# A change to a kernel

A Trainium2 kernel in raw Bass for eight cores. Each change is traced through the code before it is run; then its result is given, and at the end why.

## The inputs

From the reference program:

~~~python
kernel_name = 'mk_seq_postln_d1_jaxref_1024_518ee9'
def setup_inputs(seed: int = 0):
    np.random.seed(seed)
    _w = jnp.asarray
    def _L0_attn_setup():
        import jax, jax.numpy as jnp
        import numpy as np
        GAMMA = 0.9
        SCALE_BASE = 512.0
        def _xpos(x, downscale=False):
            B, L, D = x.shape
            half = D // 2
            scale_vec = (jnp.arange(0, D, 2, dtype=jnp.float32) + 0.4 * D) / (1.4 * D)
            power = jnp.arange(L, dtype=jnp.float32) / SCALE_BASE
            scale = scale_vec[None, :] ** power[:, None]
            if downscale:
                scale = 1.0 / scale
            inv_freq = 1.0 / 10000.0 ** (jnp.arange(half, dtype=jnp.float32) / half)
            sinusoid = jnp.arange(L, dtype=jnp.float32)[:, None] * inv_freq[None, :]
            sin = jnp.repeat(jnp.sin(sinusoid) * scale, 2, axis=-1)
            cos = jnp.repeat(jnp.cos(sinusoid) * scale, 2, axis=-1)
            x_even = x[..., 0::2]
            x_odd = x[..., 1::2]
            rot = jnp.stack((-x_odd, x_even), axis=-1).reshape(x.shape)
            return x * cos + rot * sin
        def _get_D(seq_len):
            n = jnp.arange(seq_len, dtype=jnp.float32)[:, None]
            m = jnp.arange(seq_len, dtype=jnp.float32)[None, :]
            D = GAMMA ** jnp.abs(n - m)
            return D
        key = jax.random.key(seed)
        k1, k2, k3, k4 = jax.random.split(key, 4)
        B, L, H, Dh = (8, 2048, 1024, 1024)
        X = jax.random.normal(k1, (B, L, H), dtype=jnp.float32)
        W_Q = jax.random.normal(k2, (H, Dh), dtype=jnp.float32) / H
        W_K = jax.random.normal(k3, (H, Dh), dtype=jnp.float32) / H
        W_V = jax.random.normal(k4, (H, Dh), dtype=jnp.float32) / H
        return {'X': X, 'W_Q': W_Q, 'W_K': W_K, 'W_V': W_V}
    _L0_attn_in = _L0_attn_setup()
    def _L0_ffn_setup():
        import jax, jax.numpy as jnp
        import numpy as np
        D_MODEL = 1024
        D_FF = 4096
        NUM_EXPERTS = 8
        TOP_K = 2
        BATCH = 4
        SEQ = 2048
        key = jax.random.key(seed)
        ks = jax.random.split(key, 8)
        s = 0.02
        x = jax.random.normal(ks[0], (BATCH, SEQ, D_MODEL), dtype=jnp.float32)
        router_w = jax.random.normal(ks[1], (D_MODEL, NUM_EXPERTS), dtype=jnp.float32) * s
        router_b = jnp.zeros((NUM_EXPERTS,), dtype=jnp.float32)
        W1 = jax.random.normal(ks[2], (NUM_EXPERTS, D_MODEL, D_FF), dtype=jnp.float32) * s
        b1 = jnp.zeros((NUM_EXPERTS, D_FF), dtype=jnp.float32)
        W2 = jax.random.normal(ks[3], (NUM_EXPERTS, D_FF, D_MODEL), dtype=jnp.float32) * s
        b2 = jnp.zeros((NUM_EXPERTS, D_MODEL), dtype=jnp.float32)
        return {'x': x, 'router_w': router_w, 'router_b': router_b, 'W1': W1, 'b1': b1, 'W2': W2, 'b2': b2}
    _L0_ffn_in = _L0_ffn_setup()
    _d = {
        "L0_attn_X": _L0_attn_in["X"],
        "L0_attn_W_Q": _L0_attn_in["W_Q"],
        "L0_attn_W_K": _L0_attn_in["W_K"],
        "L0_attn_W_V": _L0_attn_in["W_V"],
        "L0_ffn_router_w": _L0_ffn_in["router_w"],
        "L0_ffn_router_b": _L0_ffn_in["router_b"],
        "L0_ffn_W1": _L0_ffn_in["W1"],
        "L0_ffn_b1": _L0_ffn_in["b1"],
        "L0_ffn_W2": _L0_ffn_in["W2"],
        "L0_ffn_b2": _L0_ffn_in["b2"],
    }
    _x0 = _d["L0_attn_X"]
    _d["L0_attn_X"] = jax.random.normal(jax.random.fold_in(jax.random.key(seed), 1), (8, 4096, 1024), dtype=_x0.dtype)
    del _x0
    return _d
~~~

## The kernel

This version passes the check below. Parts that the changes do not touch are left out, as marked.

~~~python
import contextlib
import itertools
import numpy as np
import ml_dtypes
import concourse.bass as bass
import concourse.mybir as mybir
from concourse.bass_utils import run_bass_kernel_spmd
F32 = mybir.dt.float32
BF16 = mybir.dt.bfloat16
I32 = mybir.dt.int32
U32 = mybir.dt.uint32
AF = mybir.ActivationFunctionType
ALU = mybir.AluOpType
AX = mybir.AxisListType.X
L = 4096
D = 1024
DC = 8
TC = 32
NQ = 32
DFF = 4096
FC = 32
NE = 8
BAND = 384
GW = 2 * BAND + 128
TT = 256
NTILE = 2 * L // TT + NE - 1
SEG = L
NSLOT = NE * SEG + TT
FAR = 1048576.0
K_IOTA, K_THR, K_TILE, K_BASE, K_COL, K_TOK, K_ONE = 0, 8, 23, 62, 70, 72, 104
K_ALL = 112
GAMMA = 0.9
EPS = 1e-5
# ... lines 34 to 51 left out
    part = np.arange(128, dtype=np.float32)[:, None]
# ... lines 53 to 61 left out
def win_chunks(t):
    return max(0, t - BAND // 128), min(TC, t + 1 + BAND // 128)
class Steps:
    def __init__(self):
        self.n = 0
    def up(self):
        self.n += 1
        return self.n
def build():
    nc = bass.Bass("TRN2", target_bir_lowering=False)
    xt = nc.dram_tensor("xt", [D, L], F32, kind="ExternalInput").ap()
    xtok = nc.dram_tensor("xtok", [L, D], F32, kind="ExternalInput").ap()
    wq_d = nc.dram_tensor("wq", [128, DC * D], F32, kind="ExternalInput").ap()
    wk_d = nc.dram_tensor("wk", [4 * 128, 2048], F32, kind="ExternalInput").ap()
    wv_d = nc.dram_tensor("wv", [2 * 128, 4096], F32, kind="ExternalInput").ap()
    cq_d = nc.dram_tensor("cq", [512, L], F32, kind="ExternalInput").ap()
    sq_d = nc.dram_tensor("sq", [512, L], F32, kind="ExternalInput").ap()
    ck_d = nc.dram_tensor("ck", [512, L], F32, kind="ExternalInput").ap()
    sk_d = nc.dram_tensor("sk", [512, L], F32, kind="ExternalInput").ap()
    g_d = nc.dram_tensor("gband", [128, GW], F32, kind="ExternalInput").ap()
    sm_d = nc.dram_tensor("small", [128, 384], BF16, kind="ExternalInput").ap()
    k_d = nc.dram_tensor("consts", [128, K_ALL], F32, kind="ExternalInput").ap()
    empty_d = nc.dram_tensor("empty", [NSLOT, 4], I32, kind="ExternalInput").ap()
    rw_d = nc.dram_tensor("rw", [D, NE], F32, kind="ExternalInput").ap()
    rbb_d = nc.dram_tensor("rbb", [128, NE], F32, kind="ExternalInput").ap()
    wa_d = [nc.dram_tensor(f"wa{j}", [NE * 128, 2048], F32, kind="ExternalInput").ap() for j in range(4)]
    wf_d = [None] + [nc.dram_tensor(f"wf{j}", [NE * 128, 8192], F32, kind="ExternalInput").ap() for j in range(1, 8)]
    b1_d = nc.dram_tensor("b1", [NE * 128, FC], F32, kind="ExternalInput").ap()
    b2_d = nc.dram_tensor("b2", [NE, D], F32, kind="ExternalInput").ap()
    out_d = nc.dram_tensor("out", [L, D], F32, kind="ExternalOutput").ap()
    wb_d = nc.dram_tensor("wb", [NE * 128, 8192], BF16, kind="Internal").ap()
    x2k_d = nc.dram_tensor("x2k_s", [L, D], BF16, kind="Internal").ap()
    slot_d = nc.dram_tensor("slot_s", [NSLOT, 4], I32, kind="Internal").ap()
    SB_BASE = 18432
    SB_LIMIT = 229376 - 256
    class Bump:
        def __init__(self, base):
            self.off = base
        def sb(self, name, shape, dtype):
            self.off = (self.off + 31) & ~31
            t = nc.alloc_sbuf_tensor_at(name, shape, dtype, offset=self.off)
            self.off += int(np.prod(shape[1:])) * (2 if dtype == BF16 else 4)
            assert self.off <= SB_LIMIT, (name, self.off)
            return t
    P = Bump(SB_BASE)
# ... lines 107 to 140 left out
    wix_s = P.sb("wix_s", [128, NTILE], I32)
# ... lines 142 to 147 left out
    A = Bump(persist_end)
# ... lines 149 to 151 left out
    Z = Bump(kv_end)
# ... lines 153 to 160 left out
    Z = Bump(kv_end)
# ... lines 162 to 172 left out
    rsc_s = Z.sb("rsc_s", [128, 1024], F32)
    pb_s = Z.sb("pb_s", [128, GW], BF16)
    pt_s = Z.sb("pt_s", [128, 7 * 128], BF16)
    g_s = Z.sb("g_s", [128, GW], F32)
    xr_s = [Z.sb(f"xr{i}", [128, D], F32) for i in range(2)]
    Z = Bump(persist_end)
    w2_s = [Z.sb(f"w2g{g}", [128, 8192], BF16) for g in range(4)]
    w1_s = [Z.sb(f"w1g{g}", [128, 8192], BF16) for g in range(4)]
    assert Z.off == kv_end
    xg_s = [Z.sb(f"xg{i}", [128, 2 * D], BF16) for i in range(3)]
    ag_s = Z.sb("ag_s", [128, 2 * D], F32)
    h_s = Z.sb("h_s", [128, FC * TT], BF16)
    xT_s = [Z.sb(f"xT{i}", [128, DC * TT], BF16) for i in range(2)]
    b2_s = Z.sb("b2_s", [128, D], F32)
    yv_s = Z.sb("yv_s", [128, 2 * D], F32)
    on_s = Z.sb("on_s", [128, 2 * D], F32)
    psA = nc.alloc_psum_tensor("psA", [128, 1024], F32)
    psA2 = nc.alloc_psum_tensor("psA2", [128, 1024], F32)
    psB = nc.alloc_psum_tensor("psB", [128, 1024], F32)
    psT = nc.alloc_psum_tensor("psT", [128, 1024], BF16)
    psC = nc.alloc_psum_tensor("psC", [128, 512], F32)
    stack = contextlib.ExitStack()
    sem = lambda name: stack.enter_context(nc.semaphore(name))
    with stack:
# ... lines 197 to 248 left out
        zero_done = sem("zero_done")
        wb_wr = sem("wb_wr")
        sl_ld = [sem(f"sl_ld{i}") for i in range(5)]
        xg_ld = [sem(f"xg_ld{i}") for i in range(3)]
        b1_ld = [sem(f"b1_ld{i}") for i in range(2)]
        b2_ld = sem("b2_ld")
        wa_ld = [sem(f"wa_ld{k}") for k in range(4)]
        w1_ld = [sem(f"w1_ld{g}") for g in range(4)]
        w2_ld = [sem(f"w2_ld{g}") for g in range(4)]
        ag_ld = sem("ag_ld")
        xT_ps = sem("xT_ps")
        xT_cp = sem("xT_cp")
        h_ps = sem("h_ps")
        h_done = sem("h_done")
        y_ps = sem("y_ps")
        w2_half = sem("w2_half")
        ab_done = sem("ab_done")
        yv_done = sem("yv_done")
# ... lines 267 to 271 left out
        def kv_order(tb):
            idx = range(4 * tb, 4 * tb + 4)
            if tb in (0, 7):
                return [("k", i) for i in idx] + [("v", i) for i in idx]
            return [(kind, i) for i in idx for kind in ("k", "v")]
        def sp_kv(e):
            for idx in range(32):
# ... lines 279 to 282 left out
                if idx == 0:
                    e.wait_ge(xsl_ld[0], 16)
                e.dma_start(out=cs_s[sl][:, 0:512], in_=ck_d[row, col]).then_inc(cs_ld[sl], 16)
                e.dma_start(out=cs_s[sl][:, 512:1024], in_=sk_d[row, col]).then_inc(cs_ld[sl], 16)
                if idx == 8:
                    e.dma_start(out=sm_s[:], in_=sm_d).then_inc(pre_ld, 16)
# ... lines 289 to 291 left out
        def sp_turns(e, t):
            sl = t % 2
            tok = slice(t * 128, (t + 1) * 128)
            if t >= 2:
                e.wait_ge(q_rot, 2 * (t - 1))
            e.dma_start(out=cqs_s[sl][:].rearrange("p (c n) -> p c n", n=128),
                        in_=cq_d.rearrange("(c p) n -> p c n", p=128)[:, :, tok]).then_inc(cqs_ld[sl], 16)
            e.dma_start(out=sqs_s[sl][:].rearrange("p (c n) -> p c n", n=128),
                        in_=sq_d.rearrange("(c p) n -> p c n", p=128)[:, :, tok]).then_inc(cqs_ld[sl], 16)
        def sp_rows(e, t):
            if t >= 2:
                e.wait_ge(v1_add, t - 1)
            e.dma_start(out=xr_s[t % 2][:], in_=xtok[t * 128:(t + 1) * 128, :]).then_inc(xr_ld[t % 2], 16)
# ... lines 305 to 325 left out
        def _(e):
            sp_kv(e)
            sp_attention(e)
            e.wait_ge(out_wr, 32 * NTILE)
        def pool_slab(e, tb):
            if tb >= 2:
                e.wait_ge(v_ps, 4 * (tb - 1))
                e.wait_ge(k_ps, 8 * (tb - 1))
            e.dma_start(out=xsl_s[tb % 2][:].rearrange("p (c n) -> p c n", n=512),
                        in_=xt.rearrange("(c p) n -> p c n", p=128)[:, :, tb * 512:(tb + 1) * 512]
                        ).then_inc(xsl_ld[tb % 2], 16)
        def pool_kv(e):
            pool_slab(e, 0)
            for i in range(4):
                e.dma_start(out=wk_s[i][:], in_=wk_d[i * 128:(i + 1) * 128, :]).then_inc(wk_ld[i], 16)
            for i in range(2):
                e.dma_start(out=wv_s[i][:], in_=wv_d[i * 128:(i + 1) * 128, :]).then_inc(wv_ld[i], 16)
            pool_slab(e, 1)
            e.dma_start(out=rwb_s[:].rearrange("p (c e) -> p c e", e=NE),
                        in_=rw_d.rearrange("(c p) e -> p c e", p=128)).then_inc(rw_ld, 16)
            for tb in range(2, 8):
                pool_slab(e, tb)
        bound = {}
        def pool_tile_load(e, t):
            if t >= 2:
                e.wait_ge(q_ps, t - 1)
            e.dma_start(out=xq_s[t % 2][:].rearrange("p (c n) -> p c n", n=128),
                        in_=xt.rearrange("(c p) n -> p c n", p=128)[:, :, t * 128:(t + 1) * 128]
                        ).then_inc(xq_ld[t % 2], 16)
        def pool_scatter(e, u):
            sl = u % 4
            e.wait_ge(si_done, u + 1)
            e.wait_ge(pay_done, u + 1)
            if u == 0:
                e.wait_ge(empty_wr, 16)
            for k in range(2):
                e.indirect_dma_start(slot_d, bass.IndirectOffsetOnAxis(si_s[sl][:, k:k + 1], 0),
                                     pay_s[sl][:, 4 * k:4 * k + 4], None).then_inc(slot_wr[sl], 16)
        def pool_attention(e):
# ... lines 365 to 370 left out
            for t in range(NQ + 3):
                if t + 2 < NQ:
                    pool_tile_load(e, t + 2)
                if t >= 3:
                    pool_scatter(e, t - 3)
                if t < NQ:
                    rows, part = slice(t // 4 * 128, (t // 4 + 1) * 128), slice(t % 4 * 2048, (t % 4 + 1) * 2048)
                    e.dma_start(out=wb_d[rows, part], in_=wf_d[7][rows, part]).then_inc(wb_wr, 16)
                for g in range(3):
                    k = t - (8 * g + 12)
                    if 0 <= k < 4:
                        e.wait_ge(pv_ps, 8 * g + 11)
                        part = slice(k * 2048, (k + 1) * 2048)
                        if g == 0:
                            e.dma_start(out=w1_s[0][:, part], in_=wa_d[k][0:128, :]).then_inc(wa_ld[k], 16)
                        else:
                            e.dma_start(out=w1_s[g][:, part], in_=wf_d[g][0:128, part]).then_inc(w1_ld[g], 16)
                if t == NQ - 1:
                    e.wait_ge(q_ps, NQ)
                    for i in range(3):
                        z = e.memset(xg_s[i][:], 0.0)
                    z.then_inc(zero_done, 1)
                    e.wait_ge(s_ps, 4 * NQ)
                    for g in range(2):
                        e.dma_start(out=w2_s[g][:], in_=wf_d[4 + g][0:128, :]).then_inc(w2_ld[g], 16)
        def pool_slots(e, i):
            if i >= 5:
                e.wait_ge(out_wr, 32 * (i - 4))
            for h in range(2):
                at = slix0_s[:, h:h + 1] if i == 0 else slix_s[:, 2 * i + h:2 * i + h + 1]
                e.indirect_dma_start(sl_s[i % 5][:, 4 * h:4 * h + 4], None, slot_d,
                                     bass.IndirectOffsetOnAxis(at, 0)
                                     ).then_inc(sl_ld[i % 5], 16)
        def pool_tokens(e, i):
            e.wait_ge(sl_ld[i % 5], 32 * (i // 5 + 1))
            if i >= 3:
                e.wait_ge(xT_ps, 2 * (i - 2))
                e.wait_ge(ag_fill, 2 * (i - 2))
            for h in range(2):
                e.indirect_dma_start(xg_s[i % 3][:, h * D:(h + 1) * D], None, x2k_d,
                                     bass.IndirectOffsetOnAxis(sl_s[i % 5][:, 4 * h:4 * h + 1], 0),
                                     bounds_check=bound["token"], oob_is_err=False).then_inc(xg_ld[i % 3], 16)
        def pool_first_bias(e, i):
            if i >= 2:
                e.wait_ge(h_done, FC * (i - 1))
            e.indirect_dma_start(b1_s[i % 2][:], None, b1_d, bass.IndirectOffsetOnAxis(bix_s[:, i:i + 1], 0),
                                 bounds_check=bound["weight"], oob_is_err=False).then_inc(b1_ld[i % 2], 16)
        def pool_second_bias(e, i):
            if i >= 1:
                e.wait_ge(ab_done, 2 * i)
            e.indirect_dma_start(b2_s[:], None, b2_d, bass.IndirectOffsetOnAxis(eix_s[:, i:i + 1], 0),
                                 bounds_check=bound["expert"], oob_is_err=False).then_inc(b2_ld, 16)
        def pool_w1_quarter(e, i, k):
            e.wait_ge(h_ps, 16 * (i - 1) + k + 1)
            e.indirect_dma_start(w1_s[0][:, k * 2048:(k + 1) * 2048], None, wa_d[k],
                                 bass.IndirectOffsetOnAxis(wix_s[:, i:i + 1], 0),
                                 bounds_check=bound["weight"], oob_is_err=False).then_inc(wa_ld[k], 16)
        def pool_w1(e, i, g):
            e.wait_ge(h_ps, 16 * (i - 1) + 4 * g + 4)
            e.indirect_dma_start(w1_s[g][:], None, wf_d[g], bass.IndirectOffsetOnAxis(wix_s[:, i:i + 1], 0),
                                 bounds_check=bound["weight"], oob_is_err=False).then_inc(w1_ld[g], 16)
        def pool_w2(e, i, g):
            if g % 2 == 0:
                e.wait_ge(w2_half, 2 * (i - 1) + g // 2 + 1)
            else:
                e.wait_ge(y_ps, 4 * (i - 1) + g + 1)
            w = wf_d[4 + g] if g < 3 else wb_d
            e.indirect_dma_start(w2_s[g][:], None, w, bass.IndirectOffsetOnAxis(wix_s[:, i:i + 1], 0),
                                 bounds_check=bound["weight"], oob_is_err=False).then_inc(w2_ld[g], 16)
        def pool_rows_out(e, i, h):
            e.wait_ge(out_done, 2 * i + h + 1)
            e.indirect_dma_start(out_d, bass.IndirectOffsetOnAxis(sl_s[i % 5][:, 4 * h:4 * h + 1], 0),
                                 on_s[:, h * D:(h + 1) * D], None,
                                 bounds_check=bound["token"], oob_is_err=False).then_inc(out_wr, 16)
        def pool_sums_in(e, i):
            if i >= 1:
                e.wait_ge(out_wr, 32 * i)
            for h in range(2):
                e.wait_ge(ag_fill, 2 * i + h + 1)
                e.indirect_dma_start(ag_s[:, h * D:(h + 1) * D], None, out_d,
                                     bass.IndirectOffsetOnAxis(sl_s[i % 5][:, 4 * h + 2:4 * h + 3], 0),
                                     bounds_check=bound["token"], oob_is_err=False).then_inc(ag_ld, 16)
        def pool_experts(e):
            e.wait_ge(slix0_done, 2)
# ... lines 455 to 460 left out
            bound["weight"] = e.to_reg(NE * 128 - 1)
            bound["expert"] = e.to_reg(NE - 1)
            pool_slots(e, 0)
            pool_tokens(e, 0)
            e.wait_ge(slix_done, 2)
            pool_slots(e, 1)
            e.wait_ge(map_done, 3)
            pool_first_bias(e, 0)
            pool_tokens(e, 1)
            pool_slots(e, 2)
            e.wait_ge(pv_ps, NQ)
            e.dma_start(out=w1_s[3][:], in_=wf_d[3][0:128, :]).then_inc(w1_ld[3], 16)
            e.dma_start(out=w2_s[2][:], in_=wf_d[6][0:128, :]).then_inc(w2_ld[2], 16)
            e.wait_ge(wb_wr, 16 * NQ)
            e.dma_start(out=w2_s[3][:], in_=wb_d[0:128, :]).then_inc(w2_ld[3], 16)
            for i in range(NTILE):
                more = i + 1 < NTILE
                if i >= 1:
                    pool_w2(e, i, 3)
                if i + 2 < NTILE:
                    pool_tokens(e, i + 2)
                if more:
                    pool_first_bias(e, i + 1)
                    for k in range(4):
                        pool_w1_quarter(e, i + 1, k)
                if i >= 1:
                    pool_rows_out(e, i - 1, 0)
                    pool_rows_out(e, i - 1, 1)
                if more:
                    pool_w1(e, i + 1, 1)
                pool_second_bias(e, i)
                pool_sums_in(e, i)
                if more:
                    pool_w1(e, i + 1, 2)
                    pool_w1(e, i + 1, 3)
                if i + 3 < NTILE:
                    pool_slots(e, i + 3)
                if more:
                    for g in range(3):
                        pool_w2(e, i + 1, g)
            pool_rows_out(e, NTILE - 1, 0)
            pool_rows_out(e, NTILE - 1, 1)
        @block.gpsimd
        def _(e):
            pool_kv(e)
            pool_attention(e)
            pool_experts(e)
# ... lines 508 to 536 left out
        def pe_kv(e):
            for tb in range(8):
                e.wait_ge(xsl_ld[tb % 2], 16 * (tb // 2 + 1))
                for kind, idx in kv_order(tb):
                    if kind == "k":
                        pe_key(e, idx)
                    else:
                        pe_value(e, idx)
# ... lines 545 to 560 left out
        def pe_probs_transpose(e, t):
            lo, hi = win_chunks(t)
            e.wait_ge(pb_done, t + 1)
            if t == 0:
                e.wait_ge(pre_ld, 48)
            if t >= 2:
                e.wait_ge(x2t_cp, t - 1 if t < NQ - 1 else NQ - 1)
            for i in range(hi - lo):
                tr = e.transpose(psT[:, i * 128:(i + 1) * 128], pb_s[:, i * 128:(i + 1) * 128], id_s)
            tr.then_inc(pt_ps, 1)
        def pe_pv(e, t):
            lo, hi = win_chunks(t)
            e.wait_ge(q_free, min(t + 3, NQ))
            e.wait_ge(pt_cp, t + 1)
            for i in range(hi - lo):
                for nb in range(2):
                    mm = e.matmul(psB[:, nb * 512:(nb + 1) * 512], pt_s[:, i * 128:(i + 1) * 128],
                                  v_s[lo + i][:, nb * 512:(nb + 1) * 512],
                                  start=(i == 0), stop=(i == hi - lo - 1))
            mm.then_inc(pv_ps, 1)
# ... lines 581 to 597 left out
        def pe_x2_transpose(e, t):
            e.wait_ge(x2k_done, t + 1)
            e.wait_ge(pt_cp, min(t + 2, NQ) if t != NQ - 2 else NQ - 1)
            for c in range(DC):
                tr = e.transpose(psT[:, c * 128:(c + 1) * 128], x2k_t[t % 2][:, c * 128:(c + 1) * 128], id_s)
            tr.then_inc(x2_ps, 1)
        def pe_rank(e, u):
            e.wait_ge(oh_done, u + 1)
            e.wait_ge(lg_up, u + 1)
            if u >= 1:
                e.wait_ge(base_up, u)
            e.matmul(psC[:, 8:16], below_s, ohb_s[u % 4][:], start=True, stop=True)
            e.matmul(psC[:, 16:24], every_s, ohb_s[u % 4][:], start=True, stop=True).then_inc(rank_ps, 1)
        def pe_router(e, u):
            e.wait_ge(x2t_cp, u + 1)
            if u == 0:
                e.wait_ge(rw_ld, 16)
            if u >= 1:
                e.wait_ge(base_up, u)
            for di in range(DC):
                mm = e.matmul(psC[:, 0:NE], x2t_t[u % 2][:, di * 128:(di + 1) * 128],
                              rwb_s[:, di * NE:(di + 1) * NE], start=(di == 0), stop=(di == DC - 1))
            mm.then_inc(r_ps, 1)
# ... lines 621 to 648 left out
        def pe_tokens(e, i, h):
            e.wait_ge(xg_ld[i % 3], 32 * (i // 3 + 1))
            e.wait_ge(x2t_cp, NQ)
            if 2 * i + h >= 1:
                e.wait_ge(xT_cp, 2 * i + h)
            for c in range(DC):
                tr = e.transpose(psT[:, c * 128:(c + 1) * 128],
                                 xg_s[i % 3][:, h * D + c * 128:h * D + (c + 1) * 128], id_s)
            tr.then_inc(xT_ps, 1)
        def pe_first(e, i, g):
            if g >= 1:
                e.wait_ge(w1_ld[g], 16 * (i + 1) + (48 if g < 3 else 0))
            for k in range(4):
                if g == 0:
                    e.wait_ge(wa_ld[k], 16 * (i + 1))
                n = 16 * i + 4 * g + k
                ps = psA if n % 4 < 2 else psA2
                if n >= 4:
                    e.wait_ge(h_done, 2 * (n - 3))
                for b in range(2):
                    for di in range(DC):
                        mm = e.matmul(ps[:, (n % 2) * 512 + b * TT:(n % 2) * 512 + (b + 1) * TT],
                                      w1_s[g][:, k * 2048 + di * 256 + b * 128:k * 2048 + di * 256 + (b + 1) * 128],
                                      xT_s[i % 2][:, di * TT:(di + 1) * TT],
                                      start=(di == 0), stop=(di == DC - 1))
                mm.then_inc(h_ps, 1)
        def pe_second(e, i, nb, kh, h):
            c, g = 4 * i + 2 * nb + h, 2 * nb + kh
            if kh == 0 and c >= 2:
                e.wait_ge(yv_done, c - 1)
            if h == 0:
                e.wait_ge(w2_ld[g], 16 * (i + 1))
            for fc in range(16 * kh, 16 * kh + 16):
                if nb == 0 and h == 0:
                    e.wait_ge(h_done, FC * i + fc + 1)
                mm = e.matmul(psB[:, h * 512:(h + 1) * 512],
                              h_s[:, fc * TT + h * 128:fc * TT + (h + 1) * 128],
                              w2_s[g][:, (fc % 16) * 512:(fc % 16 + 1) * 512],
                              start=(fc == 0), stop=(fc == FC - 1))
            if kh == 1:
                mm.then_inc(y_ps, 1)
            elif h == 1:
                mm.then_inc(w2_half, 1)
        def pe_experts(e):
            e.wait_ge(exp_done, 4 * NQ)
# ... lines 694 to 707 left out
        def _(e):
            pe_kv(e)
            pe_attention(e)
            pe_experts(e)
        v = Steps()
        def dve_value(e, idx):
            ps = psA2 if idx % 2 == 0 else psB
            e.wait_ge(v_ps, idx + 1)
            e.tensor_copy(v_s[idx][:], ps[:]).then_inc(v_cp, 1)
        def dve_key(e, idx):
# ... lines 718 to 729 left out
            e.wait_ge(dve, v.up())
            e.tensor_sub(kt_s[pr][:, col], t1, t2).then_inc(k_rot, 1)
            e.wait_ge(k_rot, 2 * idx + 1)
            e.tensor_mul(t1, ko, Ct).then_inc(dve, 1)
            v.up()
            e.tensor_mul(t2, ke, St).then_inc(dve, 1)
            e.wait_ge(dve, v.up())
            e.tensor_add(kt_s[pr + 4][:, col], t1, t2).then_inc(k_rot, 1)
        def dve_kv(e):
            for tb in range(8):
                order = kv_order(tb)
                if tb in (0, 7):
                    order = [order[i] for i in (0, 1, 2, 4, 3, 5, 6, 7)]
                else:
                    order = [order[i ^ 1] for i in range(8)]
                for kind, idx in order:
                    if kind == "k":
                        dve_key(e, idx)
                    else:
                        dve_value(e, idx)
# ... lines 750 to 789 left out
        def dve_ln1(e, t):
            e.wait_ge(pv_ps, t + 1)
            e.wait_ge(xr_ld[t % 2], 16 * (t // 2 + 1))
            if t >= 1:
                e.wait_ge(x2k_done, t)
            e.tensor_add(v1_s[:], psB[:], xr_s[t % 2][:]).then_inc(v1_add, 1)
            e.wait_ge(v1_add, t + 1)
            dve_norm(e, v1_s[:], t, -0.5)
        def dve_max(e, t, q):
            ps = psA if q % 2 == 0 else psA2
            e.wait_ge(s_ps, 4 * t + q + 1)
            if t >= 1 and q == 0:
                e.wait_ge(eq_done, t)
            e.reduce_max(mq_s[:, q:q + 1], ps[:], axis=AX, negate=True).then_inc(m_done, 1)
        def dve_least(e, t):
            a, b, mn = s1_s[:, 0:1], s1_s[:, 1:2], s1_s[:, 2:3]
            e.wait_ge(m_done, 4 * t + 4)
            e.tensor_tensor(a, mq_s[:, 0:1], mq_s[:, 1:2], ALU.min).then_inc(dve, 1)
            v.up()
            e.tensor_tensor(b, mq_s[:, 2:3], mq_s[:, 3:4], ALU.min).then_inc(dve, 1)
            e.wait_ge(dve, v.up())
            e.tensor_tensor(mn, a, b, ALU.min).then_inc(dve, 1)
            e.wait_ge(dve, v.up())
            e.tensor_scalar(dq_s[:], mq_s[:], -1.0, mn, op0=ALU.mult, op1=ALU.add).then_inc(dq_done, 1)
        def dve_probs(e, t):
# ... lines 815 to 817 left out
            e.wait_ge(dve, v.up())
            e.reduce_sum(zz, t4, axis=AX).then_inc(dve, 1)
            e.wait_ge(dve, v.up())
            e.reciprocal(rz, zz).then_inc(dve, 1)
# ... lines 822 to 837 left out
        def dve_choose(e, u):
# ... lines 839 to 844 left out
            if u == 0:
                e.wait_ge(pre_ld, 48)
            e.tensor_add(lg_s[:], psC[:, 0:NE], rbb_s[:]).then_inc(lg_up, 1)
            e.wait_ge(lg_up, u + 1)
            e.max(mx_s[:], lg_s[:]).then_inc(dve, 1)
# ... lines 850 to 886 left out
        def dve_place(e, u):
# ... lines 888 to 900 left out
            e.wait_ge(dve, v.n)
            e.reduce_sum(rk_s[:], pr_s[:].rearrange("p (k x) -> p k x", x=8), axis=AX).then_inc(dve, 1)
            e.wait_ge(dve, v.up())
            if u >= 4:
                e.wait_ge(slot_wr[sl], 32 * (u // 4))
            e.tensor_copy(si_s[sl][:], rk_s[:]).then_inc(si_done, 1)
        def dve_map(e):
# ... lines 908 to 914 left out
            e.wait_ge(dve, v.up())
            e.reduce_sum(n_s[:], gt_s[:, 0:120].rearrange("p (x k) -> p x k", k=15), axis=AX).then_inc(dve, 1)
            e.wait_ge(dve, v.up())
            e.tensor_scalar(nt_s[:], n_s[:], 1.0, None, op0=ALU.add).then_inc(dve, 1)
# ... lines 919 to 925 left out
            e.wait_ge(dve, v.up())
            e.reduce_sum(ei_s[:], over, axis=AX).then_inc(dve, 1)
            e.wait_ge(dve, v.up())
            e.tensor_tensor(over, over, nt_s[:].unsqueeze(1).broadcast_to([128, NTILE, 8]), ALU.mult).then_inc(dve, 1)
            e.wait_ge(dve, v.up())
            e.reduce_sum(st_s[:], over, axis=AX).then_inc(dve, 1)
            e.wait_ge(dve, v.up())
            e.tensor_sub(st_s[:], tile, st_s[:]).then_inc(dve, 1)
# ... lines 934 to 937 left out
            e.wait_ge(dve, v.up())
            e.tensor_scalar(row_s[:], row_s[:], float(NE * SEG), None, op0=ALU.min).then_inc(dve, 1)
            v.up()
            e.tensor_scalar(ei_s[:], ei_s[:], float(NE - 1), None, op0=ALU.min).then_inc(dve, 1)
            e.wait_ge(dve, v.up())
            for h in range(2):
# ... lines 944 to 948 left out
            e.tensor_copy(bix_s[:], row_s[:]).then_inc(map_done, 1)
            e.tensor_copy(wix_s[:, 0:1], row_s[:, 0:1]).then_inc(dve, 1)
            v.up()
            e.tensor_copy(eix_s[:, 0:1], ei_s[:, 0:1]).then_inc(dve, 1)
# ... lines 953 to 957 left out
            e.tensor_add(eix_s[:, 1:NTILE], st_s[:, 1:NTILE], ei_s[:, 1:NTILE]).then_inc(map_done, 1)
            e.tensor_add(wix_s[:, 1:NTILE], st_s[:, 1:NTILE], row_s[:, 1:NTILE]).then_inc(map_done, 1)
        def dve_attention(e):
            e.wait_ge(pre_ld, 48)
# ... lines 962 to 991 left out
        def dve_tokens(e, i, h):
            e.wait_ge(xT_ps, 2 * i + h + 1)
            if i >= 2:
                e.wait_ge(h_ps, 16 * (i - 1))
            e.tensor_copy(xT_s[i % 2][:].rearrange("p (c n) -> p c n", n=TT)[:, :, h * 128:(h + 1) * 128],
                          psT[:].rearrange("p (c n) -> p c n", n=128)).then_inc(xT_cp, 1)
        def dve_fill(e, i):
            e.wait_ge(xg_ld[i % 3], 32 * (i // 3 + 1))
            if i == 0:
                e.wait_ge(zero_done, 1)
                e.wait_ge(pt_ps, NQ)
            else:
                e.wait_ge(sum_done, 2 * i)
            for h in range(2):
                e.tensor_copy(ag_s[:, h * D:(h + 1) * D], xg_s[i % 3][:, h * D:(h + 1) * D]).then_inc(ag_fill, 1)
        def dve_weigh(e, i, j):
            nb, h = j // 2, j % 2
            e.wait_ge(y_ps, 4 * i + j + 1)
            if j == 0 and i >= 1:
                e.wait_ge(out_done, 2 * i)
            gate = sl_s[i % 5][:, 4 * h + 1:4 * h + 2].bitcast(F32)
            cols = slice(h * D + nb * 512, h * D + (nb + 1) * 512)
            e.tensor_scalar(yv_s[:, cols], psB[:, h * 512:(h + 1) * 512], gate, None,
                            op0=ALU.mult).then_inc(yv_done, 1)
        def dve_sum(e, i, h):
            if h == 0:
                e.wait_ge(ag_ld, 32 * (i + 1))
                e.wait_ge(b2_ld, 16 * (i + 1))
            gate = sl_s[i % 5][:, 4 * h + 1:4 * h + 2].bitcast(F32)
            a, y = ag_s[:, h * D:(h + 1) * D], yv_s[:, h * D:(h + 1) * D]
            e.scalar_tensor_tensor(a, b2_s[:], gate, a, op0=ALU.mult, op1=ALU.add).then_inc(ab_done, 1)
            e.wait_ge(ab_done, 2 * i + h + 1)
            e.wait_ge(yv_done, 4 * i + h + 3)
            e.tensor_add(y, y, a).then_inc(sum_done, 1)
        def dve_tile_norm(e, i, h):
            e.wait_ge(sum_done, 2 * i + h + 1)
            dve_norm(e, yv_s[:, h * D:(h + 1) * D], NQ + 2 * i + h, sl_s[i % 5][:, 4 * h + 3:4 * h + 4].bitcast(F32))
# ... lines 1029 to 1045 left out
        def _(e):
            dve_kv(e)
            dve_attention(e)
            dve_experts(e)
        a_ = Steps()
        def act_kv(e):
            for idx in range(32):
                if idx >= 2:
                    e.wait_ge(k_rot, 2 * (idx - 1))
                for half in range(2):
                    e.wait_ge(k_ps, 2 * idx + half + 1)
                    cols = slice(half * 512, (half + 1) * 512)
                    e.copy(kf_s[idx % 2][:, cols], psA[:, cols]).then_inc(kf_cp, 1)
        def act_norm(e, vbuf, dst, done, i, half):
            e.wait_ge(vep_done, i + 1)
            e.activation(s1_s[:, 10:11], s1_s[:, 13:14], AF.Ln).then_inc(act, 1)
            e.wait_ge(act, a_.up())
            if i >= 1:
                e.wait_ge(nmr_done, i)
            e.activation(s1_s[:, 11:12], s1_s[:, 10:11], AF.Exp, scale=half).then_inc(rstd_done, 1)
            e.wait_ge(rstd_done, i + 1)
            e.wait_ge(nmr_done, i + 1)
            e.activation(dst, vbuf, AF.Identity, bias=s1_s[:, 12:13], scale=s1_s[:, 11:12]).then_inc(done, 1)
        def act_exp(e, t, q):
            ps = psA if q % 2 == 0 else psA2
            e.wait_ge(m_done, 4 * t + q + 1)
            if t >= 1 and q == 0:
                e.wait_ge(pb_done, t)
            e.activation(exp_s[:, q * 1024:(q + 1) * 1024], ps[:], AF.Exp, bias=mq_s[:, q:q + 1],
                         accum_out=zq_s[:, q:q + 1]).then_inc(exp_done, 1)
        def act_choose(e, u):
            e.wait_ge(nd_done, u + 1)
            e.activation(ga_s[:, 1:2], ga_s[:, 0:1], AF.Exp).then_inc(e2_done, 1)
        def act_rest(e, t):
            e.wait_ge(dq_done, t + 1)
            e.wait_ge(exp_done, 4 * t + 4)
            e.activation(eq_s[:], dq_s[:], AF.Exp).then_inc(eq_done, 1)
        def act_probs_copy(e, u):
            lo, hi = win_chunks(u)
            e.wait_ge(pt_ps, u + 1)
            if u >= 1:
                e.wait_ge(pv_ps, u)
            e.copy(pt_s[:, 0:(hi - lo) * 128], psT[:, 0:(hi - lo) * 128]).then_inc(pt_cp, 1)
        def act_x2t_copy(e, u):
            e.wait_ge(x2_ps, u + 1)
            if u >= 2:
                e.wait_ge(r_ps, u - 1)
            e.copy(x2t_t[u % 2][:], psT[:]).then_inc(x2t_cp, 1)
        def act_ln1(e, u):
            e.wait_ge(v1_add, u + 1)
            if u >= 2:
                e.wait_ge(x2k_wr[u % 2], 16 * (u // 2))
                e.wait_ge(x2_ps, u - 1)
            act_norm(e, v1_s[:], x2k_t[u % 2][:], x2k_done, u, -0.5)
# ... lines 1100 to 1124 left out
        def act_tile_norm(e, i, h):
            if h == 0 and i >= 1:
                e.wait_ge(out_wr, 32 * i)
            act_norm(e, yv_s[:, h * D:(h + 1) * D], on_s[:, h * D:(h + 1) * D], out_done, NQ + 2 * i + h,
                     sl_s[i % 5][:, 4 * h + 3:4 * h + 4].bitcast(F32))
        def act_experts(e):
            for i in range(NTILE):
                e.wait_ge(b1_ld[i % 2], 16 * (i // 2 + 1))
                if i >= 1:
                    e.wait_ge(y_ps, 4 * i)
                for fc in range(FC):
                    n, b = 16 * i + fc // 2, fc % 2
                    ps = psA if n % 4 < 2 else psA2
                    e.wait_ge(h_ps, n + 1)
                    e.activation(h_s[:, fc * TT:(fc + 1) * TT],
                                 ps[:, (n % 2) * 512 + b * TT:(n % 2) * 512 + (b + 1) * TT], AF.Relu,
# ... lines 1141 to 1146 left out
        def _(e):
            act_kv(e)
            act_attention(e)
            act_experts(e)
    return nc
def kernel(L0_attn_X, L0_attn_W_Q, L0_attn_W_K, L0_attn_W_V,
# ... lines 1153 to 1158 left out
    wk_p = np.ascontiguousarray(
        np.asarray(L0_attn_W_K, f32)[:, perm].reshape(DC, 128, 2, 4, 128).transpose(3, 1, 0, 2, 4)).reshape(512, 2048)
    wv = np.ascontiguousarray(
        np.asarray(L0_attn_W_V, f32).reshape(DC, 128, 2, 512).transpose(2, 1, 0, 3)).reshape(256, 4096)
    rbb = np.ascontiguousarray(np.broadcast_to(
        np.asarray(L0_ffn_router_b, f32)[None, :], (128, NE)))
    w1 = np.asarray(L0_ffn_W1, f32).reshape(NE, DC, 128, 4, 4, 256).transpose(3, 0, 2, 4, 1, 5).reshape(
        4, NE, 128, 4, 2048)
    w2 = np.asarray(L0_ffn_W2, f32).reshape(NE, 2, 16, 128, 2, 512).transpose(4, 1, 0, 3, 2, 5).reshape(
        4, NE, 128, 16, 512)
    wf = [np.ascontiguousarray(w[j]).reshape(NE * 128, 8192) for w in (w1, w2) for j in range(4)]
    wa = [np.ascontiguousarray(w1[0, :, :, j]).reshape(NE * 128, 2048) for j in range(4)]
    b1 = np.ascontiguousarray(
        np.asarray(L0_ffn_b1, f32).reshape(NE, FC, 128).transpose(0, 2, 1)).reshape(NE * 128, FC)
    b2 = np.ascontiguousarray(np.asarray(L0_ffn_b2, f32))
    rw = np.ascontiguousarray(np.asarray(L0_ffn_router_w, f32))
    X = np.asarray(L0_attn_X, f32)
    nc = build()
    in_maps = []
    for b in range(8):
        xb = np.ascontiguousarray(X[b])
        in_maps.append({
            "xt": np.ascontiguousarray(xb.T), "xtok": xb,
            "wq": wq_p, "wk": wk_p, "wv": wv,
            "cq": cq, "sq": sq, "ck": ck, "sk": sk, "gband": g,
            "small": small, "consts": consts, "empty": empty, "rw": rw, "rbb": rbb,
            "b1": b1, "b2": b2, **{f"wf{j}": wf[j] for j in range(1, 8)}, **{f"wa{j}": wa[j] for j in range(4)},
        })
    res = run_bass_kernel_spmd(nc, in_maps, core_ids=list(range(8)))
    return np.stack([res.results[b]["out"] for b in range(8)], axis=0)
~~~

## The check

Each version is built for the chip and then run in the instruction-level simulator with its race detector on. The run must end, and the outputs must be finite and agree with the reference within bounds. A version can fail by a data race, a semaphore race, a deadlock, NaN or inf, wrong values, a read of memory that it has not written, or a refusal by the build. The simulator fills memory that was never written with NaN and refuses most reads of bytes that still belong to an earlier tile.

## Change 1, to the kernel above

~~~diff
--- before.py
+++ after.py
@@ -84,8 +84,12 @@
     empty_d = nc.dram_tensor("empty", [NSLOT, 4], I32, kind="ExternalInput").ap()
     rw_d = nc.dram_tensor("rw", [D, NE], F32, kind="ExternalInput").ap()
     rbb_d = nc.dram_tensor("rbb", [128, NE], F32, kind="ExternalInput").ap()
-    wa_d = [nc.dram_tensor(f"wa{j}", [NE * 128, 2048], F32, kind="ExternalInput").ap() for j in range(4)]
-    wf_d = [None] + [nc.dram_tensor(f"wf{j}", [NE * 128, 8192], F32, kind="ExternalInput").ap() for j in range(1, 8)]
+    wa_d = [nc.dram_tensor(f"wa{j}", [NE * 128, 4096], F32, kind="ExternalInput").ap() for j in range(2)]
+    wb1_d = nc.dram_tensor("wb1", [NE * 128, 8192], F32, kind="ExternalInput").ap()
+    wcd_d = nc.dram_tensor("wcd", [NE * 128, 16384], F32, kind="ExternalInput").ap()
+    w2ab_d = nc.dram_tensor("w2ab", [NE * 128, 16384], F32, kind="ExternalInput").ap()
+    w2c_d = nc.dram_tensor("w2c", [NE * 128, 8192], F32, kind="ExternalInput").ap()
+    w2d_d = nc.dram_tensor("w2d", [NE * 128, 8192], F32, kind="ExternalInput").ap()
     b1_d = nc.dram_tensor("b1", [NE * 128, FC], F32, kind="ExternalInput").ap()
     b2_d = nc.dram_tensor("b2", [NE, D], F32, kind="ExternalInput").ap()
     out_d = nc.dram_tensor("out", [L, D], F32, kind="ExternalOutput").ap()
@@ -176,8 +180,11 @@
     g_s = Z.sb("g_s", [128, GW], F32)
     xr_s = [Z.sb(f"xr{i}", [128, D], F32) for i in range(2)]
     Z = Bump(persist_end)
-    w2_s = [Z.sb(f"w2g{g}", [128, 8192], BF16) for g in range(4)]
-    w1_s = [Z.sb(f"w1g{g}", [128, 8192], BF16) for g in range(4)]
+    w2ab_s = Z.sb("w2ab_s", [128, 16384], BF16)
+    w2_s = [w2ab_s[:, 0:8192], w2ab_s[:, 8192:16384]] + [Z.sb(f"w2g{g}", [128, 8192], BF16)[:] for g in (2, 3)]
+    w1_s = [Z.sb(f"w1g{g}", [128, 8192], BF16)[:] for g in (0, 1)]
+    w1cd_s = Z.sb("w1cd_s", [128, 16384], BF16)
+    w1_s += [w1cd_s[:, 0:8192], w1cd_s[:, 8192:16384]]
     assert Z.off == kv_end
     xg_s = [Z.sb(f"xg{i}", [128, 2 * D], BF16) for i in range(3)]
     ag_s = Z.sb("ag_s", [128, 2 * D], F32)
@@ -252,9 +259,13 @@
         xg_ld = [sem(f"xg_ld{i}") for i in range(3)]
         b1_ld = [sem(f"b1_ld{i}") for i in range(2)]
         b2_ld = sem("b2_ld")
-        wa_ld = [sem(f"wa_ld{k}") for k in range(4)]
-        w1_ld = [sem(f"w1_ld{g}") for g in range(4)]
-        w2_ld = [sem(f"w2_ld{g}") for g in range(4)]
+        wa_ld = [sem(f"wa_ld{k}") for k in range(2)]
+        wb1_ld = sem("wb1_ld")
+        wcd_ld = sem("wcd_ld")
+        w1d_ld = sem("w1d_ld")
+        w2ab_ld = sem("w2ab_ld")
+        w2c_ld = sem("w2c_ld")
+        w2d_ld = sem("w2d_ld")
         ag_ld = sem("ag_ld")
         xT_ps = sem("xT_ps")
         xT_cp = sem("xT_cp")
@@ -375,24 +386,26 @@
                     pool_scatter(e, t - 3)
                 if t < NQ:
                     rows, part = slice(t // 4 * 128, (t // 4 + 1) * 128), slice(t % 4 * 2048, (t % 4 + 1) * 2048)
-                    e.dma_start(out=wb_d[rows, part], in_=wf_d[7][rows, part]).then_inc(wb_wr, 16)
+                    e.dma_start(out=wb_d[rows, part], in_=w2d_d[rows, part]).then_inc(wb_wr, 16)
                 for g in range(3):
                     k = t - (8 * g + 12)
                     if 0 <= k < 4:
                         e.wait_ge(pv_ps, 8 * g + 11)
                         part = slice(k * 2048, (k + 1) * 2048)
                         if g == 0:
-                            e.dma_start(out=w1_s[0][:, part], in_=wa_d[k][0:128, :]).then_inc(wa_ld[k], 16)
+                            col = slice(k % 2 * 2048, (k % 2 + 1) * 2048)
+                            e.dma_start(out=w1_s[0][:, part], in_=wa_d[k // 2][0:128, col]).then_inc(wa_ld[k // 2], 16)
+                        elif g == 1:
+                            e.dma_start(out=w1_s[1][:, part], in_=wb1_d[0:128, part]).then_inc(wb1_ld, 16)
                         else:
-                            e.dma_start(out=w1_s[g][:, part], in_=wf_d[g][0:128, part]).then_inc(w1_ld[g], 16)
+                            e.dma_start(out=w1_s[2][:, part], in_=wcd_d[0:128, part]).then_inc(wcd_ld, 16)
                 if t == NQ - 1:
                     e.wait_ge(q_ps, NQ)
                     for i in range(3):
                         z = e.memset(xg_s[i][:], 0.0)
                     z.then_inc(zero_done, 1)
                     e.wait_ge(s_ps, 4 * NQ)
-                    for g in range(2):
-                        e.dma_start(out=w2_s[g][:], in_=wf_d[4 + g][0:128, :]).then_inc(w2_ld[g], 16)
+                    e.dma_start(out=w2ab_s[:], in_=w2ab_d[0:128, :]).then_inc(w2ab_ld, 16)
         def pool_slots(e, i):
             if i >= 5:
                 e.wait_ge(out_wr, 32 * (i - 4))
@@ -420,23 +433,31 @@
                 e.wait_ge(ab_done, 2 * i)
             e.indirect_dma_start(b2_s[:], None, b2_d, bass.IndirectOffsetOnAxis(eix_s[:, i:i + 1], 0),
                                  bounds_check=bound["expert"], oob_is_err=False).then_inc(b2_ld, 16)
-        def pool_w1_quarter(e, i, k):
-            e.wait_ge(h_ps, 16 * (i - 1) + k + 1)
-            e.indirect_dma_start(w1_s[0][:, k * 2048:(k + 1) * 2048], None, wa_d[k],
+        def pool_w1a(e, i, k):
+            e.wait_ge(h_ps, 16 * (i - 1) + 2 * (k + 1))
+            e.indirect_dma_start(w1_s[0][:, k * 4096:(k + 1) * 4096], None, wa_d[k],
                                  bass.IndirectOffsetOnAxis(wix_s[:, i:i + 1], 0),
                                  bounds_check=bound["weight"], oob_is_err=False).then_inc(wa_ld[k], 16)
-        def pool_w1(e, i, g):
-            e.wait_ge(h_ps, 16 * (i - 1) + 4 * g + 4)
-            e.indirect_dma_start(w1_s[g][:], None, wf_d[g], bass.IndirectOffsetOnAxis(wix_s[:, i:i + 1], 0),
-                                 bounds_check=bound["weight"], oob_is_err=False).then_inc(w1_ld[g], 16)
-        def pool_w2(e, i, g):
-            if g % 2 == 0:
-                e.wait_ge(w2_half, 2 * (i - 1) + g // 2 + 1)
-            else:
-                e.wait_ge(y_ps, 4 * (i - 1) + g + 1)
-            w = wf_d[4 + g] if g < 3 else wb_d
-            e.indirect_dma_start(w2_s[g][:], None, w, bass.IndirectOffsetOnAxis(wix_s[:, i:i + 1], 0),
-                                 bounds_check=bound["weight"], oob_is_err=False).then_inc(w2_ld[g], 16)
+        def pool_w1b(e, i):
+            e.wait_ge(h_ps, 16 * (i - 1) + 8)
+            e.indirect_dma_start(w1_s[1], None, wb1_d, bass.IndirectOffsetOnAxis(wix_s[:, i:i + 1], 0),
+                                 bounds_check=bound["weight"], oob_is_err=False).then_inc(wb1_ld, 16)
+        def pool_w1cd(e, i):
+            e.wait_ge(h_ps, 16 * (i - 1) + 16)
+            e.indirect_dma_start(w1cd_s[:], None, wcd_d, bass.IndirectOffsetOnAxis(wix_s[:, i:i + 1], 0),
+                                 bounds_check=bound["weight"], oob_is_err=False).then_inc(wcd_ld, 16)
+        def pool_w2ab(e, i):
+            e.wait_ge(y_ps, 4 * (i - 1) + 2)
+            e.indirect_dma_start(w2ab_s[:], None, w2ab_d, bass.IndirectOffsetOnAxis(wix_s[:, i:i + 1], 0),
+                                 bounds_check=bound["weight"], oob_is_err=False).then_inc(w2ab_ld, 16)
+        def pool_w2c(e, i):
+            e.wait_ge(w2_half, i)
+            e.indirect_dma_start(w2_s[2], None, w2c_d, bass.IndirectOffsetOnAxis(wix_s[:, i:i + 1], 0),
+                                 bounds_check=bound["weight"], oob_is_err=False).then_inc(w2c_ld, 16)
+        def pool_w2d(e, i):
+            e.wait_ge(y_ps, 4 * i)
+            e.indirect_dma_start(w2_s[3], None, wb_d, bass.IndirectOffsetOnAxis(wix_s[:, i:i + 1], 0),
+                                 bounds_check=bound["weight"], oob_is_err=False).then_inc(w2d_ld, 16)
         def pool_rows_out(e, i, h):
             e.wait_ge(out_done, 2 * i + h + 1)
             e.indirect_dma_start(out_d, bass.IndirectOffsetOnAxis(sl_s[i % 5][:, 4 * h:4 * h + 1], 0),
@@ -469,35 +490,34 @@
             pool_tokens(e, 1)
             pool_slots(e, 2)
             e.wait_ge(pv_ps, NQ)
-            e.dma_start(out=w1_s[3][:], in_=wf_d[3][0:128, :]).then_inc(w1_ld[3], 16)
-            e.dma_start(out=w2_s[2][:], in_=wf_d[6][0:128, :]).then_inc(w2_ld[2], 16)
+            e.dma_start(out=w1_s[3][:], in_=wcd_d[0:128, 8192:16384]).then_inc(w1d_ld, 16)
+            e.dma_start(out=w2_s[2], in_=w2c_d[0:128, :]).then_inc(w2c_ld, 16)
             e.wait_ge(wb_wr, 16 * NQ)
-            e.dma_start(out=w2_s[3][:], in_=wb_d[0:128, :]).then_inc(w2_ld[3], 16)
+            e.dma_start(out=w2_s[3], in_=wb_d[0:128, :]).then_inc(w2d_ld, 16)
             for i in range(NTILE):
                 more = i + 1 < NTILE
                 if i >= 1:
-                    pool_w2(e, i, 3)
+                    pool_w2d(e, i)
                 if i + 2 < NTILE:
                     pool_tokens(e, i + 2)
                 if more:
                     pool_first_bias(e, i + 1)
-                    for k in range(4):
-                        pool_w1_quarter(e, i + 1, k)
+                    for k in range(2):
+                        pool_w1a(e, i + 1, k)
                 if i >= 1:
                     pool_rows_out(e, i - 1, 0)
                     pool_rows_out(e, i - 1, 1)
                 if more:
-                    pool_w1(e, i + 1, 1)
+                    pool_w1b(e, i + 1)
                 pool_second_bias(e, i)
                 pool_sums_in(e, i)
                 if more:
-                    pool_w1(e, i + 1, 2)
-                    pool_w1(e, i + 1, 3)
+                    pool_w1cd(e, i + 1)
                 if i + 3 < NTILE:
                     pool_slots(e, i + 3)
                 if more:
-                    for g in range(3):
-                        pool_w2(e, i + 1, g)
+                    pool_w2ab(e, i + 1)
+                    pool_w2c(e, i + 1)
             pool_rows_out(e, NTILE - 1, 0)
             pool_rows_out(e, NTILE - 1, 1)
         @block.gpsimd
@@ -656,11 +676,15 @@
                                  xg_s[i % 3][:, h * D + c * 128:h * D + (c + 1) * 128], id_s)
             tr.then_inc(xT_ps, 1)
         def pe_first(e, i, g):
-            if g >= 1:
-                e.wait_ge(w1_ld[g], 16 * (i + 1) + (48 if g < 3 else 0))
+            if g == 1:
+                e.wait_ge(wb1_ld, 64 + 16 * i)
+            if g == 2:
+                e.wait_ge(wcd_ld, 64 + 16 * i)
+            if g == 3 and i == 0:
+                e.wait_ge(w1d_ld, 16)
             for k in range(4):
-                if g == 0:
-                    e.wait_ge(wa_ld[k], 16 * (i + 1))
+                if g == 0 and k % 2 == 0:
+                    e.wait_ge(wa_ld[k // 2], 32 + 16 * i)
                 n = 16 * i + 4 * g + k
                 ps = psA if n % 4 < 2 else psA2
                 if n >= 4:
@@ -676,8 +700,8 @@
             c, g = 4 * i + 2 * nb + h, 2 * nb + kh
             if kh == 0 and c >= 2:
                 e.wait_ge(yv_done, c - 1)
-            if h == 0:
-                e.wait_ge(w2_ld[g], 16 * (i + 1))
+            if h == 0 and g != 1:
+                e.wait_ge((w2ab_ld, None, w2c_ld, w2d_ld)[g], 16 * (i + 1))
             for fc in range(16 * kh, 16 * kh + 16):
                 if nb == 0 and h == 0:
                     e.wait_ge(h_done, FC * i + fc + 1)
@@ -1167,7 +1191,9 @@
     w2 = np.asarray(L0_ffn_W2, f32).reshape(NE, 2, 16, 128, 2, 512).transpose(4, 1, 0, 3, 2, 5).reshape(
         4, NE, 128, 16, 512)
     wf = [np.ascontiguousarray(w[j]).reshape(NE * 128, 8192) for w in (w1, w2) for j in range(4)]
-    wa = [np.ascontiguousarray(w1[0, :, :, j]).reshape(NE * 128, 2048) for j in range(4)]
+    pairs = lambda a, j: np.concatenate([a[j], a[j + 1]], axis=1)
+    wa = [np.ascontiguousarray(wf[0][:, j * 4096:(j + 1) * 4096]) for j in range(2)]
+    wcd, w2ab = pairs(wf, 2), pairs(wf, 4)
     b1 = np.ascontiguousarray(
         np.asarray(L0_ffn_b1, f32).reshape(NE, FC, 128).transpose(0, 2, 1)).reshape(NE * 128, FC)
     b2 = np.ascontiguousarray(np.asarray(L0_ffn_b2, f32))
@@ -1182,7 +1208,8 @@
             "wq": wq_p, "wk": wk_p, "wv": wv,
             "cq": cq, "sq": sq, "ck": ck, "sk": sk, "gband": g,
             "small": small, "consts": consts, "empty": empty, "rw": rw, "rbb": rbb,
-            "b1": b1, "b2": b2, **{f"wf{j}": wf[j] for j in range(1, 8)}, **{f"wa{j}": wa[j] for j in range(4)},
+            "b1": b1, "b2": b2, **{f"wa{j}": wa[j] for j in range(2)},
+            "wb1": wf[1], "wcd": wcd, "w2ab": w2ab, "w2c": wf[6], "w2d": wf[7],
         })
     res = run_bass_kernel_spmd(nc, in_maps, core_ids=list(range(8)))
     return np.stack([res.results[b]["out"] for b in range(8)], axis=0)
~~~

### Trace

**Step 1. Diff in order.**
- DRAM inputs: `wa_d` becomes 2 × [1024, 4096]. `wf_d` gives way to `wb1`, `wcd`, `w2ab`, `w2c` and `w2d`.
- SBUF: `w2ab_s` and `w1cd_s` are 16384-wide tiles; `w2_s` and `w1_s` become lists of APs.
- Semaphores: two `wa_ld`, plus `wb1_ld`, `wcd_ld`, `w1d_ld`, `w2ab_ld`, `w2c_ld` and `w2d_ld`.
- Preloads in `pool_attention`: new sources and semaphores; w2 groups 0 and 1 merge into one DMA.
- Pool loaders: `pool_w1a`, `pool_w1b`, `pool_w1cd`, `pool_w2ab`, `pool_w2c` and `pool_w2d`, with new waits.
- `pool_experts`: preload sources and semaphores, and the loader calls.
- `pe_first` and `pe_second`: load waits only.
- Host: `pairs`, `wa`, `wcd`, `w2ab` and the input map.

**Step 2. Space and shapes.** Does `assert Z.off == kv_end` still hold? Per partition the order is w2ab 32768 bytes, w2g2 and w2g3 at 16384 each, w1g0 and w1g1 at 16384 each, and w1cd 32768. That totals 131072, as did eight tiles of 16384, and every size is a multiple of 32. Each group keeps its old address. `w2_s[g][:, ...]` slices a two-dimensional AP of [128, 8192], so the later slices remain in range.

**Step 3. Host data.** `wa[0]` is columns 0:4096 of `wf[0]`, which are old quarters 0 and 1, each 2048 wide. The preload for k=3 takes `wa_d[1]` with col 2048:4096, the fourth quarter, and writes part 6144:8192. `pairs(wf, 2)` puts `wf[2]` before `wf[3]`, so `wcd_d[0:128, 8192:16384]` is group 3. `pairs(wf, 4)` is `wf[4]` then `wf[5]`, matching `w2_s[0]` and `w2_s[1]`. The input map supplies every new declared name. `wb_d` is now filled from `w2d` = `wf[7]`, the same bytes as before.

**Step 4. W1 counts.** Are the preloads fully waited for?
- `wa_ld[0]` gets 16 at k=0 and at k=1, total 32; `pe_first` waits `32 + 16 * i` at k=0 and k=2, so 32 for tile 0, 48 for tile 1 and 640 for tile 38.
- `wb1_ld` and `wcd_ld` get four increments each, 64; the waits are `64 + 16 * i`.
- Group 3 at tile 0 waits `w1d_ld` for 16. From tile 1 on it has no wait of its own, but group 2's `wcd_ld` wait precedes it on the tensor queue and covers the one DMA that fills both halves, provided groups run in ascending order; that loop is in the left-out part of `pe_experts`.

**Step 5. W1 overwrites.** Does a load for tile i begin before tile i-1 has finished with it? `h_ps` rises once per k, 16 per tile. `pool_w1a` with i=1 waits for 2 and then 4; n=0,1 read columns 0:4096 and n=2,3 the remainder. `pool_w1b` waits 8, the end of group 1. `pool_w1cd` waits 16, the end of groups 2 and 3. For i=20 the values are 306, 308, 312 and 320. Each is the last reader's increment, and these readers passed the previous load wait first, so the load semaphores are ordered too. The Trainium skill's warning that two DMAs in flight on one semaphore can mix their counts does not bite the preloads, since their full total is awaited.

**Step 6. W2 groups 0 and 1.** `pool_w2ab` waits `4 * (i - 1) + 2`. `y_ps` rises at `kh == 1` for each h, so 2 means both h of nb=0 have finished, kh=1 included. Both halves of `w2ab_s` have then been read. For i=1 the value is 2, and for i=38 it is 150. On the reading side, g=1 drops its wait. If kh=0 precedes kh=1, as accumulation with `start=(fc == 0)` requires, the g=0 wait covers it.

**Step 7. W2 group 3.** `pool_w2d` waits `4 * i`, and the old expression `4 * (i - 1) + 3 + 1` equals it. All readers of tile i-1 are then complete. This place closes by arithmetic.

**Step 8. W2 group 2.** The new wait is `e.wait_ge(w2_half, i)`. What does `w2_half` count? In `pe_second`, unchanged there:
`if kh == 1: mm.then_inc(y_ps, 1)`
`elif h == 1: mm.then_inc(w2_half, 1)`
It rises at kh=0, h=1, for nb=0 and again for nb=1: two per tile. The removed wait agrees: `2 * (i - 1) + g // 2 + 1` at g=2 is 2i.

Does i suffice? `w2_s[2]` is read at g = 2·nb + kh = 2, thus nb=1, kh=0. Its last read in tile i-1 is the matmul that raises `w2_half` to 2i.
- Tile 0, call `pool_w2c(e, 1)`: waits for 1, met by nb=0, kh=0. The safe value is 2.
- Call with i=2: waits for 2, already true when tile 0 ended its kh=0 work; the safe value is 4.
- Call with i=20: waits 20, safe 40. Call with i=38: waits 38, safe 76.

**Step 9. Does another wait cover it?** Just before it on the pool queue is `pool_w2ab(e, i + 1)`, which waits `y_ps` for 4i+2. That proves nb=0 of tile i complete, not nb=1. Earlier in the trip, `pool_slots(e, i + 3)` waits on outputs of tile i-1; `pool_w1cd` on `h_ps`; `pool_sums_in` on `ag_fill` and tile i-1 outputs. None follows nb=1, kh=0 of tile i. On the tensor side, `w2c_ld` for 16·(i+1) orders reads after tile i's load, not before tile i+1's. So the indirect write into `w2_s[2]` is unordered with those 32 matmuls.

**Step 10. Is the overlap reached in time?** The gate opens when nb=0 ends, exactly when PE turns to nb=1, kh=0: 32 matmuls of 512 columns, about 7 µs at the skill's warm gap of 216 ns. The DMA has about 1 µs to first byte and touches all 128 partitions. The overlap is typical. Some indices may fall out of bounds and be skipped where the expert stays the same (the left-out part of `dve_map` decides), but a tile starting another expert must load new rows.

**Step 11. Side effect.** PE's wait on `w2c_ld` for tile 0 need not have passed before tile 1's increments begin, so that semaphore is unordered there as well. In the likely timing tile i's load has long landed, and the new DMA's data writes precede its increments; the memory conflict is met first.

**Step 12. Weighing.** The regrouped layouts and the other counts close. `pool_w2c` counts one per tile on a semaphore that rises two per tile, leaving a write to `w2_s[2]` unordered with the matmuls reading it. A data race is forecast, ahead of the semaphore race and of any wrong values.

Verdict before the run: it fails with a data race (chance of passing: 4 in 100).

### Result

The version failed with a data race.

~~~text
RaceCondition: Single-core race (core 0)
WRITE(w2g2_175) without proper synchronization with prior op READ(w2g2_175) which is PE instruction #6685, but this WRITE is only synchronized with PE instructions through #6684. The current op is SDMA packets on SWDGE queue 0 (qPoolDynamic) engines 0,1,2,3,4,5,6,7,8,9,10,11,12,13,14,15 (#184 on engine 0).
Prior Instruction I-9772 :  PE Matmult out=[dt.float32@psB_set:[[1024, 128], [1, 512]]] in=[dt.bfloat16@w2g2_175_set:[[8192, 128], [1, 512]], dt.bfloat16@h_s_184_set:[[8192, 128], [1, 128]]] start_tensor_calc=True stop_tensor_calc=False tile_size=(128, 128) tile_position=(0, 0) 
Current Instruction I-932 :  PL DMACopy out=[dt.bfloat16@w2g2_175_set:[[8192, 128], [1, 8192]]] in=[dt.float32@w2c_set:[[8192, 1024], [1, 8192]], dt.int32@wix_s_88_set+1:[[39, 128], [1, 1]], R[Pool_val_1023_878]] queue=qPoolDynamic mode=Copy oob_is_err=False cce_op=AluOpType.bypass single_packet=False ant_dge_precooked=False  update:S[w2c_ld]+=16
  F
~~~

## Trying a fix

Steps 8 and 9 found this fault: `pool_w2c` counts one `w2_half` per tile, not two. Its SWDGE write to `w2g2` is ordered only through PE #6684. The unprotected #6685 is a `start=True` matmul into `psB`, fitting the first read at nb=1, kh=0.

~~~diff
--- before.py
+++ after.py
@@ -452,5 +452,5 @@
                                  bounds_check=bound["weight"], oob_is_err=False).then_inc(w2ab_ld, 16)
         def pool_w2c(e, i):
-            e.wait_ge(w2_half, i)
+            e.wait_ge(w2_half, 2 * i)
             e.indirect_dma_start(w2_s[2], None, w2c_d, bass.IndirectOffsetOnAxis(wix_s[:, i:i + 1], 0),
                                  bounds_check=bound["weight"], oob_is_err=False).then_inc(w2c_ld, 16)
~~~

`2 * i` is reached only at the last `w2_s[2]` read of tile i-1, for i=1 at 2 and for i=38 at 76. It also follows that tile's `w2c_ld` wait, so the load counts become ordered. The kernel before the change held the pool queue at the same value, so a deadlock is unlikely. The other regrouped waits close in the printed lines; a hidden fault in the wide loads or the left-out loops is the remaining risk. Chance of passing: 94 in 100.

The patched version passed the check.

The run confirms that `2 * i` supplies the missing order; the patched version was not run on a chip. The patch cures the fault: the count is reached at the last read of `w2_s[2]` in the previous tile, so no more order is added than needed. It gives up only the unsafe overlap of load and reads, keeps the regrouped loads, and needs no second place mended.

## Why change 1 failed

The rule is in `pe_second`: a load into `w2_s[2]` may start only after the last kh=0 matmul of nb=1 in the tile before, and `w2_half` rises once for each `nb`, so twice per tile. Before the change, `2 * (i - 1) + g // 2 + 1` gave 2i at g=2 and protected these reads.

Harm on a chip is unclear, not run. Nothing orders the pair, and an overlap would multiply with another expert's weights. Yet the larger `w2ab` DMA is queued ahead, and the Trainium skill's DMA page says descriptors of one engine's queue start in order, so timing may hide it.

The trace in hindsight. The forecast before the first run was right, by the true cause, which steps 8 and 9 had found.

Step 9 errs in "`pool_slots(e, i + 3)` waits on outputs of tile i-1". Its wait becomes `32 * (i - 1)`, which covers tiles up to i-2; the conclusion stands.

Step 10's "The overlap is typical" is unsupported: it omits `w2ab` ahead on the queue. Its destination is 128 × 16384 × 2 = 4194304 bytes, about 9.6 µs at 436 GB/s, against about 6.9 µs for 32 matmuls.

Step 11's semaphore doubt is gone in the patched version, since the wait for 2i follows the previous wait on `w2c_ld`. Steps 4 and 6 lean on the left-out loop order in `pe_experts`; step 10 leans on `dve_map`.

To carry over. When a change splits a generic loader into special ones, recompute each wait from the increments per tile on its semaphore and check that the count, or another wait that comes before the load, reaches the last reader of the buffer being overwritten.
